# A change to a kernel

A Trainium2 kernel in raw Bass. Each change is traced through the code before it is run; then its result is given, and at the end why.

## The kernel

This version passes the check below. Parts that the changes do not touch are left out, as marked.

~~~python
from contextlib import ExitStack
import concourse.bass as bass
from concourse import mybir
F32 = mybir.dt.float32
F32R = mybir.dt.float32r
BF16 = mybir.dt.bfloat16
U32 = mybir.dt.uint32
ALU = mybir.AluOpType
ACT = mybir.ActivationFunctionType
AX = mybir.AxisListType
P = 128
BATCH = 2
SEQ = 1024
TOK = BATCH * SEQ
CH = 512
NCH = TOK // CH
# ... lines 17 to 19 left out
KH = HID // P
E_IN = 256
EB = E_IN // P
STATES = 16
RANK = 64
TAPS = 4
EXPERTS = 16
INTER = 64
TOPK = 4
PAIRS = EXPERTS // 2
REST = 32
ROUTE_SCALE = 2.5
TILES = TOK // P
HEADS = 16
HD = 64
GROUP = 4
# ... lines 36 to 40 left out
COLS = [slice(ch * CH, (ch + 1) * CH) for ch in range(NCH)]
HALF = [slice(h * CH, (h + 1) * CH) for h in range(2)]
PE_EVENTS = (
# ... lines 44 to 46 left out
    "moe_logits", "moe_turned", "moe_gate", "moe_up", "moe_spread", "moe_down",
    "at_qk", "at_v", "at_scores", "at_best", "at_turned_scores", "at_pv",
    "at_mean", "at_square", "at_turn_mask", "at_turn_shift", "at_out",
)
ACT_EVENTS = (
    "norm_squared", "norm_logs",
# ... lines 53 to 59 stand in the diff
    "consts", "norm_centred", "norm_done", "norm_scaled",
# ... lines 61 to 72 stand in the diff
    "x_load0", "x_load1", "x_load2", "x_load3", "ident_load", "ffn_load", "mamba_load", "moe_load", "attn_load",
    "head_load0", "head_load1", "attn_out_load", "parts_move0", "parts_move1", "mask_move0", "mask_move1",
    "shift_move0", "shift_move1", "den_move",
    "recip_move", "recip_spread", "stores",
# ... lines 77 to 81 left out
        self.eng, self.met = engine, {}
    def wait_ge(self, sem, value):
        if value > self.met.get(sem.name, 0):
            self.eng.wait_ge(sem, value)
            self.met[sem.name] = value
def load_logs(act):
    act.eng.preload_act_table_set("natural_log_exp_and_others")
def products(pe, out, first, last, w, x):
    (w_hi, w_lo), (x_hi, x_lo) = w, x
    pe.eng.matmul(out, w_hi, x_hi, start=first, stop=False)
    pe.eng.matmul(out, w_lo, x_hi, start=False, stop=False)
    return pe.eng.matmul(out, w_hi, x_lo, start=False, stop=last)
def norm_mean(pe, c, ps, src):
    pe.eng.matmul(ps, c.mean_mat[:], src, start=True, stop=True).then_inc(c.sem["norm_mean"])
def norm_centre(dve, c, n, ps, src, dst):
    dve.wait_ge(c.sem["norm_mean"], n + 1)
    dve.eng.tensor_tensor(dst, src, ps, ALU.subtract).then_inc(c.sem["norm_centred"])
def norm_square(act, c, n, dst, inv):
    act.wait_ge(c.sem["norm_centred"], n + 1)
    act.eng.activation(inv, dst, ACT.Square).then_inc(c.sem["norm_squared"])
def norm_variance(pe, c, n, ps, inv):
    pe.wait_ge(c.sem["norm_squared"], n + 1)
    pe.eng.matmul(ps, c.mean_mat[:], inv, start=True, stop=True).then_inc(c.sem["norm_var"])
def norm_inverse(act, c, n, ps, inv, sq):
    logs = c.sem["norm_logs"]
    act.wait_ge(c.sem["norm_var"], n + 1)
    act.eng.activation(inv, ps, ACT.Ln, bias=c.eps[:, 0:1]).then_inc(logs)
    act.wait_ge(logs, 3 * n + 1)
    act.eng.activation(inv, inv, ACT.Exp, scale=-0.5).then_inc(logs)
    act.wait_ge(logs, 3 * n + 2)
    act.eng.activation(sq, inv, ACT.Square).then_inc(logs)
def norm_finish(dve, c, n, ps, dst, inv, sq):
    done = c.sem["norm_done"]
    dve.wait_ge(c.sem["norm_logs"], 3 * n + 3)
    dve.eng.scalar_tensor_tensor(sq, ps, c.eps[:, 0:1], sq, ALU.add, ALU.mult).then_inc(done)
    dve.wait_ge(done, 3 * n + 1)
    dve.eng.scalar_tensor_tensor(sq, sq, 3.0, inv, ALU.subtract, ALU.mult).then_inc(done)
    dve.wait_ge(done, 3 * n + 2)
    dve.eng.scalar_tensor_tensor(dst, dst, -0.5, sq, ALU.mult, ALU.mult).then_inc(done)
# ... lines 121 to 145 left out
def ffn_pe(c, m_, t):
    pe, sem, w = c.pe, c.sem, c.ffn_parts
    n0 = 4 * t
# ... lines 149 to 156 left out
    for first in range(0, NCH, 2):
# ... lines 158 to 170 left out
        for layer, name in enumerate(("h1", "h2")):
            for m in range(KH):
                for j in range(2):
                    hi, lo = m_.parts[layer][j]
                    ps = m_.ps[ffn_bank(first, name, m, j)]
                    ffn_bank_free(pe, c, t, first, name, m, j)
                    for k in range(KH):
                        pe.wait_ge(sem["ffn_lo"], ffn_v(t, first, layer, k, j) + 1)
                        mm = products(pe, ps, k == 0, k == KH - 1,
# ... lines 180 to 192 stand in the diff
            hi, lo = m_.parts[0][j]
            ps = m_.ps[ffn_bank(first, "out", 0, j)]
            ffn_bank_free(pe, c, t, first, "out", 0, j)
            for k in range(KH):
                pe.wait_ge(sem["ffn_lo"], ffn_v(t, first, 2, k, j) + 1)
                mm = products(pe, ps, k == 0, k == KH - 1, [part[:, k, :] for part in w["w3"]],
                              (hi[:, k, :], lo[:, k, :]))
            mm.then_inc(sem["ffn_out"])
    pe.wait_ge(sem["x_ffn"], (t + 1) * NCH)
def ffn_act(c, m_, t):
    act, sem = c.act, c.sem
    n0 = 4 * t
# ... lines 205 to 209 left out
    if t == 0:
        act.wait_ge(sem["ffn_load"], c.ffn_load_count)
        for k, (hi, _) in c.ffn_parts.items():
            act.eng.activation(hi[:], m_.raw[k][:], ACT.Copy).then_inc(sem["ffn_w_hi"])
    for first in range(0, NCH, 2):
        for m in range(KH):
            for j in range(2):
# ... lines 217 to 220 left out
                act.eng.activation(m_.silu[u % FFN_U % 3][:], m_.ps[ffn_bank(first, "gate", m, j)], ACT.Silu,
                                   scale=c.s1[:, m:m + 1]).then_inc(sem["ffn_silu"])
        for layer, (name, s) in enumerate((("h1", c.sh1), ("h2", c.sh2))):
            for m in range(KH):
                for j in range(2):
                    v = ffn_v(t, first, layer + 1, m, j)
                    act.wait_ge(sem["ffn_layer"], ffn_l(t, first, layer, m, j) + 1)
                    act.wait_ge(sem["ffn_lo"], v - 4 + 1)
# ... lines 229 to 238 stand in the diff
    act.wait_ge(sem["x_ffn"], (t + 1) * NCH)
def ffn_dve(c, m_, t):
    dve, sem = c.dve, c.sem
    n0 = 4 * t
    def split_xn(i, ch):
        dve.wait_ge(sem["norm_done"], 3 * (n0 + ch) + 3)
        dve.eng.tensor_copy(m_.xn_hi[:, COLS[ch]], m_.xn[i]).then_inc(sem["ffn_xn_hi"])
        dve.wait_ge(sem["ffn_xn_hi"], t * NCH + ch + 1)
        dve.eng.tensor_tensor(m_.xn_lo[:, COLS[ch]], m_.xn[i], m_.xn_hi[:, COLS[ch]].bitcast(F32),
                              ALU.subtract).then_inc(sem["ffn_xn_lo"])
    def split_hidden(v, j, layer, m):
        hi = m_.parts[layer][j][0]
        dve.eng.tensor_copy(hi[:, m, :], m_.hid[v % FFN_V % 4][:]).then_inc(sem["ffn_hi"])
# ... lines 252 to 259 left out
    if t == 0:
        dve.wait_ge(sem["ffn_load"], c.ffn_load_count)
        dve.eng.tensor_scalar(c.half_s3[:], c.half_s3[:], 0.5, None, ALU.mult).then_inc(sem["ffn_half"])
        for i, (k, (hi, lo)) in enumerate(c.ffn_parts.items()):
            dve.wait_ge(sem["ffn_w_hi"], i + 1)
            dve.eng.tensor_tensor(lo[:], m_.raw[k][:], hi[:].bitcast(F32), ALU.subtract).then_inc(sem["ffn_w_lo"])
        dve.wait_ge(sem["ffn_half"], 1)
        dve.wait_ge(sem["ffn_w_lo"], len(c.ffn_parts))
    for first in range(0, NCH, 2):
        for m in range(KH):
            for j in range(2):
# ... lines 271 to 273 left out
                if v % FFN_V >= 4:
                    dve.wait_ge(sem["ffn_lo"], v - 4 + 1)
                dve.eng.scalar_tensor_tensor(
                    m_.hid[v % FFN_V % 4][:], m_.ps[ffn_bank(first, "up", m, j)], c.s2[:, m:m + 1],
                    m_.silu[u % FFN_U % 3][:], ALU.mult, ALU.mult).then_inc(sem["ffn_prod"])
# ... lines 279 to 282 left out
        for layer in range(2):
            for m in range(KH):
                for j in range(2):
                    v = ffn_v(t, first, layer + 1, m, j)
                    dve.wait_ge(sem["ffn_gelu"], ffn_l(t, first, layer, m, j) + 1)
                    if layer == 1:
                        dve.wait_ge(sem["ffn_layer"], ffn_l(t, first, 0, KH - 1, j) + 1)
                    elif first:
# ... lines 291 to 306 stand in the diff
            ch = first + j
            dve.wait_ge(sem["ffn_out"], t * NCH + ch + 1)
            dve.eng.scalar_tensor_tensor(
                c.x[:, COLS[ch]], m_.ps[ffn_bank(first, "out", 0, j)], c.half_s3[:, 0:1], c.x[:, COLS[ch]],
                ALU.mult, ALU.add).then_inc(sem["x_ffn"])
    dve.wait_ge(sem["x_ffn"], (t + 1) * NCH)
def ffn_pool(c, m_, t):
    pool, sem = c.pool, c.sem
    if t == 0:
        pool.wait_ge(sem["ffn_w_lo"], len(c.ffn_parts))
    def split_hidden(v, j, layer, m):
        hi, lo = m_.parts[layer][j]
        pool.wait_ge(sem["ffn_hi"], v + 1)
        pool.eng.tensor_tensor(lo[:, m, :], m_.hid[v % FFN_V % 4][:], hi[:, m, :].bitcast(F32),
                               ALU.subtract).then_inc(sem["ffn_lo"])
    for first in range(0, NCH, 2):
        for layer in range(3):
# ... lines 324 to 327 left out
def ffn(nc, c, t):
    with ExitStack() as mem:
        def sb(name, shape, dt=F32, where=mem):
            return where.enter_context(nc.sbuf_tensor(f"{name}_{t}", shape, dt))
        m = Core()
        xn = sb("ffn_xn", [P, 2, CH])
        m.xn = [xn[:, j, :] for j in range(2)]
        m.xn_hi = sb("ffn_xn_hi", [P, TOK], F32R)
        m.xn_lo = sb("ffn_xn_lo", [P, TOK], F32R)
        scratch = sb("ffn_scratch", [P, 4, CH])
        m.inv = [scratch[:, 2 * j, :] for j in range(2)]
        m.sq = [scratch[:, 2 * j + 1, :] for j in range(2)]
        m.silu = [sb(f"ffn_silu{i}", [P, CH]) for i in range(3)]
        m.hid = [sb(f"ffn_hid{i}", [P, CH]) for i in range(4)]
        banks = [mem.enter_context(nc.psum_tensor(f"ffn_ps{i}_{t}", [P, CH], F32))[:] for i in range(8)]
# ... lines 343 to 350 left out
        m.parts = [[(sb(f"ffn_hi{layer}{j}", [P, KH, CH], F32R), sb(f"ffn_lo{layer}{j}", [P, KH, CH], F32R))
                    for j in range(2)] for layer in range(2)]
# ... lines 353 to 358 left out
MB_DECAYS, MB_STATES_HELD = 4, 4
# ... lines 360 to 394 left out
def mamba_pe(c, m):
    pe, sem = c.pe, c.sem
    def product(b, p, taps=None):
        kind, eb, h = MB_PREP[b][p]
        ps = mb_bank(m, b, p)
        before = (b, p - (1 if b else 4))
# ... lines 401 to 410 left out
        elif kind == "conv":
            pe.wait_ge(sem["mb_start"], 2 + EB * TAPS)
            pe.wait_ge(sem["mb_x_out"], 4 * b + (1 - eb) * 2 + h + 1)
            for k in taps or range(TAPS):
                mm = pe.eng.matmul(ps, m.conv_diag[:, eb, k, :], m.conv_in[:, eb, k + h * CH:k + (h + 1) * CH],
# ... lines 416 to 418 left out
        elif kind == "rank":
            pe.wait_ge(sem["mb_xs"], 4 * b + 2 * h + 2)
            for e in range(EB):
                mm = pe.eng.matmul(ps, c.x_w[:, e, :], m.xs[b][:, e, HALF[h]], start=(e == 0), stop=(e == EB - 1))
# ... lines 423 to 427 left out
    def spread_b(i):
# ... lines 429 to 435 left out
        for h in range(2):
            mm = pe.eng.matmul(m.b_ps[:, HALF[h]], m.pick[:, n:n + 1].to_broadcast([RANK, P]), m.bc[b][:, HALF[h]],
# ... lines 438 to 449 left out
    def add_to_y(i, h):
        b, eb, n = mb_part(i)
        pe.wait_ge(sem["mb_hc"], i + 1)
# ... lines 453 to 457 left out
        mm = pe.eng.matmul(m.y_ps[:, HALF[h]], c.ident[:], m.state[i % MB_STATES_HELD][:, HALF[h]],
# ... lines 459 to 461 left out
    def project_out(b, h):
# ... lines 463 to 471 left out
        for eb in range(EB):
            mm = pe.eng.matmul(ps, c.out_w[:, eb, :], m.dtx[b][:, eb, HALF[h]], start=(eb == 0), stop=(eb == EB - 1))
        mm.then_inc(sem["mb_out"])
    for ch in range(NCH):
        pe.eng.matmul(m.banks[ch], c.mean_mat[:], c.x[:, COLS[ch]], start=True, stop=True).then_inc(sem["mb_mean"])
    for ch in range(NCH):
# ... lines 478 to 508 left out
    act, sem = c.act, c.sem
# ... lines 510 to 512 left out
        act.eng.activation(m.inv1[ch], m.inv1[ch], ACT.Exp, scale=-0.5).then_inc(logs)
# ... lines 514 to 521 left out
        act.eng.activation(m.inv2[ch], m.inv2[ch], ACT.Exp, scale=-0.5).then_inc(logs)
        act.wait_ge(logs, 3 * ch + 2)
        act.eng.activation(m.sq2[ch], m.inv2[ch], ACT.Square, scale=(1.0 + EPS) ** 0.5).then_inc(logs)
# ... lines 525 to 563 left out
        act.eng.activation(m.e_neg, m.e_neg, ACT.Exp, scale=-1.0).then_inc(logs)
# ... lines 565 to 567 left out
        act.eng.activation(m.log1p, m.e_neg, ACT.Ln, bias=1.0).then_inc(logs)
# ... lines 569 to 571 left out
            act.wait_ge(sem["mb_hc"], i - 2)
# ... lines 573 to 586 left out
    for ch in range(NCH):
# ... lines 588 to 590 left out
    for ch in range(3):
# ... lines 592 to 609 left out
    for ch in range(2, NCH):
# ... lines 611 to 654 left out
    dve, sem = c.dve, c.sem
# ... lines 656 to 692 left out
        ch = 2 * b + h
# ... lines 694 to 700 left out
    for ch in range(NCH):
# ... lines 702 to 709 left out
    for ch in range(2):
# ... lines 711 to 720 left out
    for ch in range(2, NCH):
# ... lines 722 to 741 left out
    for ch in range(2, NCH):
# ... lines 743 to 748 left out
            dve.wait_ge(sem["mb_dtx"], b * EB + eb)
# ... lines 750 to 758 left out
            dve.wait_ge(sem["mb_soft"], 3 * (b1 * EB + eb1))
# ... lines 760 to 777 left out
def mamba_pool(c, m):
    pool, sem = c.pool, c.sem
    soft = sem["mb_soft"]
    for i in range(MB_ITEMS):
# ... lines 782 to 787 left out
                                   ALU.mult).then_inc(sem["mb_dtx"])
        pool.wait_ge(sem["mb_scan"], i + 1)
        pool.wait_ge(sem["mb_c_out"], 2 * i + 2)
        pool.eng.tensor_tensor(m.state[i % MB_STATES_HELD], m.state[i % MB_STATES_HELD], m.c_sb[i % 3],
                               ALU.mult).then_inc(sem["mb_hc"])
        if i - 1 in MB_SOFTPLUS_TICK:
# ... lines 794 to 797 left out
            pool.eng.tensor_scalar(m.dtx[b][:, eb, :], m.e_neg, 1.0, -1.0, ALU.add, ALU.add).then_inc(soft)
        if i - 2 in MB_SOFTPLUS_TICK:
# ... lines 800 to 802 left out
            pool.eng.tensor_tensor(m.dtx[b][:, eb, :], m.e_neg, m.dtx[b][:, eb, :], ALU.subtract).then_inc(soft)
        if i - 3 in MB_SOFTPLUS_TICK:
# ... lines 805 to 808 left out
            pool.eng.tensor_tensor(m.log1p, m.log1p, m.dtx[b][:, eb, :], ALU.add).then_inc(soft)
    pool.wait_ge(sem["x_mamba"], NCH)
def mamba(nc, c):
    with ExitStack() as mem:
        def sb(name, shape, dt=F32):
            return mem.enter_context(nc.sbuf_tensor(name, shape, dt))
# ... lines 815 to 818 left out
        m.xn = sb("mb_xn", [P, TOK])
# ... lines 820 to 837 left out
        tiles = [mem.enter_context(nc.psum_tensor(f"mb_{k}_ps", [P, 2 * CH], F32)) for k in ("y", "c", "b", "u")]
        m.banks = [tile[:, HALF[h]] for tile in tiles for h in range(2)]
        m.y_ps, _, m.b_ps, m.u_ps = tiles
        m.c_ps = m.banks[2]
        mamba_pe(c, m)
        mamba_act(c, m)
        mamba_dve(c, m)
        mamba_pool(c, m)
MOE_G = NCH * (PAIRS + 1)
MOE_W = ("gate_in", "up_in", "experts_w2", "shared_in", "shared_w2")
# ... lines 848 to 855 stand in the diff
    if g == 0:
        return 0, 1, 4
    if g == 1:
        return 2, 3, 5
    return take % 6, (take + 1) % 6, (take + 2) % 6
def moe_bank_free(pe, c, t, take):
# ... lines 862 to 867 stand in the diff
    else:
        g = take // 3
        while 3 * g - g // (PAIRS + 1) > take:
            g -= 1
        while 3 * (g + 1) - (g + 1) // (PAIRS + 1) <= take:
            g += 1
        kind = ("gate", "up", "spread")[take - (3 * g - g // (PAIRS + 1))]
    if kind == "gate":
        pe.wait_ge(c.sem["moe_silu"], g0 + g + 1)
    else:
        ch, p = divmod(g, PAIRS + 1)
        if p == PAIRS:
            pe.wait_ge(c.sem["moe_prod"], g0 + g + 1)
        elif kind == "up":
# ... lines 882 to 887 stand in the diff
    for ch in range(NCH):
# ... lines 889 to 900 stand in the diff
        if p == PAIRS:
            rows = slice(0, INTER)
            w_gate = [w[:, 0:INTER] for w in m.parts["shared_in"]]
            w_up = [w[:, INTER:2 * INTER] for w in m.parts["shared_in"]]
        else:
            rows = slice(0, P)
            w_gate = [w[:, p, :] for w in m.parts["gate_in"]]
# ... lines 908 to 922 stand in the diff
    def expert_out(g):
        ch, p = divmod(g, PAIRS + 1)
        rows = slice(0, INTER if p == PAIRS else P)
        w = m.parts["shared_w2"] if p == PAIRS else [w[:, p, :] for w in m.parts["experts_w2"]]
# ... lines 927 to 946 stand in the diff
        expert_out(g)
    pe.wait_ge(sem["x_moe"], (t + 1) * NCH)
def moe_act(c, m, t):
# ... lines 950 to 1038 stand in the diff
        gate_bank, up_bank, spread_bank = moe_banks(g)
        prod, silu = m.prod[g % 3][rows, :], m.silu[g % 3][rows, :]
        dve.wait_ge(sem["moe_up"], g0 + g + 1)
        dve.wait_ge(sem["moe_silu"], g0 + g + 1)
        if g >= 3:
            dve.wait_ge(sem["moe_lo"], g0 + g - 3 + 1)
        if p == PAIRS:
            dve.eng.scalar_tensor_tensor(prod, m.ring[up_bank][rows, :], 0.5, silu,
                                         ALU.mult, ALU.mult).then_inc(sem["moe_prod"])
        else:
            i = (t * NCH + ch) * PAIRS + p
            dve.eng.tensor_tensor(prod, silu, m.ring[up_bank], ALU.mult).then_inc(sem["moe_mult"])
# ... lines 1051 to 1077 stand in the diff
        def sb(name, shape, dt=F32):
            return mem.enter_context(nc.sbuf_tensor(f"{name}_{t}", shape, dt))
        m = Core()
        m.xn = sb("moe_xn", [P, TOK])
        m.xn_hi = sb("moe_xn_hi", [P, TOK], F32R)
        m.xn_lo = sb("moe_xn_lo", [P, TOK], F32R)
        scratch = sb("moe_scratch", [P, 2, TOK])
        m.inv = [scratch[:, 0, COLS[ch]] for ch in range(NCH)]
        m.sq = [scratch[:, 1, COLS[ch]] for ch in range(NCH)]
        m.scores = sb("moe_scores", [P, TILES, EXPERTS])
        m.biased = sb("moe_biased", [P, TILES, EXPERTS])
        m.scores_flat = m.scores[:].rearrange("p t e -> p (t e)")
        m.biased_flat = m.biased[:].rearrange("p t e -> p (t e)")
# ... lines 1091 to 1101 stand in the diff
        m.loads = {k: sb(f"moe_{k}", shape) for k, shape in MOE_LOADS.items()}
        m.weights = {k: m.loads[k] for k in MOE_W}
        if t == 0:
            c.sp.wait_ge(c.sem["x_ffn"], 2 * NCH)
        else:
            c.sp.wait_ge(c.sem["x_attn"], NH // 2)
        for k, tile in m.loads.items():
# ... lines 1109 to 1116 stand in the diff
        moe_pool(c, m, t)
AT_FIRST, AT_LAST = -BLK * 2, BLK * (NH - 1) + BLK * 5
STATS = 7
SHIFT_ROW, MASK_ROW = 0, 32
CROSS, MAIN = 0, 1
# ... lines 1122 to 1165 left out
    sem = c.sem
# ... lines 1167 to 1188 left out
    for ch in range(NCH):
        norm_mean(pe, c, m.banks[ch], c.x[:, COLS[ch]])
    for ch in range(NCH):
# ... lines 1192 to 1195 left out
    act, sem = c.act, c.sem
    load_logs(act)
    for ch in range(NCH):
        norm_square(act, c, 12 + ch, m.xn[:, COLS[ch]], m.inv[ch])
    for ch in range(NCH):
# ... lines 1201 to 1203 left out
    for ch in range(NCH):
        act.wait_ge(sem["norm_done"], 3 * (12 + ch) + 3)
# ... lines 1206 to 1209 left out
    dve, sem = c.dve, c.sem
    for ch in range(NCH):
        norm_centre(dve, c, 12 + ch, m.banks[ch], c.x[:, COLS[ch]], m.xn[:, COLS[ch]])
    for ch in range(NCH):
        norm_finish(dve, c, 12 + ch, m.banks[4 + ch], m.xn[:, COLS[ch]], m.inv[ch], m.sq[ch])
    for ch in range(NCH):
# ... lines 1216 to 1228 left out
def split_head_weights(c, m, h):
    pool, sem = c.pool, c.sem
    hi, lo = m.head_w[h % 2]
# ... lines 1232 to 1237 left out
    pool, sem = c.pool, c.sem
    pool.wait_ge(sem["x_moe"], NCH)
# ... lines 1240 to 1254 left out
    sp, sem = c.sp, c.sem
    sp.wait_ge(sem["x_moe"], NCH)
# ... lines 1257 to 1260 left out
def attention_sp(c, m):
    sp, sem = c.sp, c.sem
# ... lines 1263 to 1266 left out
    def move_parts(h):
# ... lines 1268 to 1272 left out
        zeros = m.zeros[:]
# ... lines 1274 to 1277 left out
        hi, lo = m.qk_hi[:].bitcast(F32), m.qk_lo[:].bitcast(F32)
# ... lines 1279 to 1317 left out
def attention_pe(c, m):
    pe, sem = c.pe, c.sem
    def slot(kind, h, k=0):
        return m.ps[m.slot_no[kind, h, k] % 3]
    def project(h):
        hi, lo = (w[:].rearrange("p a d -> p (a d)") for w in m.head_w[h % 2])
# ... lines 1324 to 1326 left out
        for hf in range(2):
            tok = slice(h // HEADS * SEQ + hf * CH, h // HEADS * SEQ + (hf + 1) * CH)
            for n, (w, x) in enumerate(((hi, m.xn_hi), (lo, m.xn_hi), (hi, m.xn_lo))):
                mm = pe.eng.matmul(ps[:, HALF[hf]], w, x[:, tok], start=(n == 0), stop=(n == 2))
        mm.then_inc(sem["at_qk"])
    def values(g, part):
        b, first = g * GROUP // HEADS, g * GROUP % HEADS
        ps = slot("values", g, part)
        cols = slice(first * HD, (first + GROUP) * HD)
# ... lines 1336 to 1338 left out
        for i in range(BLK // 2):
            blk = part * (BLK // 2) + i
            tok = slice(b * SEQ + blk * P, b * SEQ + (blk + 1) * P)
            for n, (x, w) in enumerate(((m.xn_hi, m.wv_hi), (m.xn_lo, m.wv_hi), (m.xn_hi, m.wv_lo))):
                mm = pe.eng.matmul(ps[:, i * width:(i + 1) * width], x[:, tok], w[:, cols], start=(n == 0), stop=(n == 2))
        mm.then_inc(sem["at_v"])
    def scores(h, blk):
        q, k = m.Q[h % SLOTS], m.K[h % SLOTS]
        ps = slot("scores", h, blk)
        rows = slice(blk * P, (blk + 1) * P)
# ... lines 1349 to 1352 left out
        for hf in range(2):
            mm = pe.eng.matmul(ps[:, HALF[hf]], q[:, MAIN, rows], k[:, MAIN, HALF[hf]], start=False, stop=True)
# ... lines 1355 to 1370 left out
    def best(h, blk):
# ... lines 1372 to 1375 left out
        for hf in range(2):
            mm = pe.eng.matmul(ps[:, HALF[hf]], q[:, MAIN, blk * P:(blk + 1) * P], k[:, MAIN, HALF[hf]],
# ... lines 1378 to 1397 left out
    def weigh(h, blk):
        e = h * BLK + blk
        g, i = h // GROUP, h % GROUP
        with_ones = m.v_hi[:, blk, i, :, :]
        pe.wait_ge(sem["at_hi"], e + 1)
        pe.wait_ge(sem["at_v_ones"], 1)
        pe.wait_ge(sem["at_v_lo"], 2 * g + 1 + blk // (BLK // 2))
        if blk == 0 and h:
            pe.wait_ge(sem["at_pv_out"], h)
        for hf in range(2):
            pe.eng.matmul(m.pv_ps[:, HALF[hf]], with_ones, m.e_hi[e % 3][:, HALF[hf]], start=(blk == 0), stop=False)
        for hf in range(2):
            pe.eng.matmul(m.pv_ps[0:HD, HALF[hf]], m.v_lo[:, blk, i, :], m.e_hi[e % 3][:, HALF[hf]],
                          start=False, stop=False)
        pe.wait_ge(sem["at_lo"], e + 1)
        for hf in range(2):
            mm = pe.eng.matmul(m.pv_ps[:, HALF[hf]], with_ones, m.e_lo[e % 3][:, HALF[hf]],
                               start=False, stop=(blk == BLK - 1))
        mm.then_inc(sem["at_pv"])
# ... lines 1417 to 1450 left out
def attention_act(c, m):
    act, sem = c.act, c.sem
    def slot(kind, h, k=0):
# ... lines 1454 to 1504 left out
def attention_dve(c, m):
    dve, sem = c.dve, c.sem
    stats = sem["at_stats"]
    def slot(kind, h, k=0):
# ... lines 1509 to 1572 left out
    for t in range(AT_FIRST, AT_LAST):
# ... lines 1574 to 1582 left out
        if (h := pair_due(t - 1)) is not None:
            pair, b = h % HEADS // 2, h // HEADS
            cols = slice(b * SEQ, (b + 1) * SEQ)
# ... lines 1586 to 1614 left out
    pool, sem = c.pool, c.sem
# ... lines 1616 to 1645 left out
def attention(nc, c):
    with ExitStack() as mem:
        def sb(name, shape, dt=F32, where=mem):
            return where.enter_context(nc.sbuf_tensor(name, shape, dt))
# ... lines 1650 to 1655 left out
        m.xn_hi = sb("at_xn_hi", [P, TOK], F32R)
        m.xn_lo = sb("at_xn_lo", [P, TOK], F32R)
        m.Q = [sb(f"at_q_{i}", [P, 2, SEQ], F32R) for i in range(SLOTS)]
        m.K = [sb(f"at_k_{i}", [P, 2, SEQ], F32R) for i in range(SLOTS)]
        m.zeros = sb("at_zeros", [1, SEQ])
        m.v_hi = sb("at_v_hi", [P, BLK, GROUP, 2, HD], F32R)
        with ExitStack() as early:
# ... lines 1663 to 1667 left out
            m.banks = [early.enter_context(nc.psum_tensor(f"at_nps{i}", [P, CH], F32))[:] for i in range(8)]
# ... lines 1669 to 1695 left out
        m.pv_ps = mem.enter_context(nc.psum_tensor("at_pv_ps", [P, 2 * CH], F32))
        m.ps = [mem.enter_context(nc.psum_tensor(f"at_ps{i}", [P, 2 * CH], F32)) for i in range(3)]
# ... lines 1698 to 1703 left out
def build(nc, a, out):
    c = Core()
    with ExitStack() as mem:
        def sb(name, shape, dt=F32, where=mem):
            return where.enter_context(nc.sbuf_tensor(name, shape, dt))
        c.sem = {name: mem.enter_context(nc.semaphore(name))
# ... lines 1710 to 1716 stand in the diff
        c.ident = sb("ident", [P, P])
        c.eps = sb("eps", [P, 1])
        c.neg_big = sb("neg_big", [P, 1])
        for ch in range(NCH):
            nc.sync.dma_start(c.x[:, COLS[ch]], a["x"][:, COLS[ch]]).then_inc(c.sem[f"x_load{ch}"], 16)
        nc.scalar.dma_start(c.ident[:], a["ident"]).then_inc(c.sem["ident_load"], 16)
# ... lines 1723 to 1731 left out
        for engine in (c.pe, c.act, c.dve):
# ... lines 1733 to 1737 left out
            c.ffn_parts = {k: tuple(sb(f"{k}_{part}", shape, F32R, early) for part in ("hi", "lo"))
                           for k, shape in shapes.items()}
# ... lines 1740 to 1767 left out
        for ch in range(NCH):
            c.sp.wait_ge(c.sem["x_moe"], NCH + ch + 1)
# ... lines 1770 to 1773 left out
        c.sp.wait_ge(c.sem["moe_load"], 16 * len(MOE_LOADS) * 2)
# ... lines 1775 to 1783 left out
def laid_out(v):
    import numpy as np
    def blocks(w, k):
        return np.ascontiguousarray(w.reshape(k, P, -1).transpose(1, 0, 2))
    def cols(w, k):
        return np.ascontiguousarray(w.reshape(k, P).T)
    T = lambda w: np.ascontiguousarray(w.T)
    L0, F, L1, M = "L0_attn_", "L0_ffn_", "L1_attn_", "L1_ffn_"
    w13 = v[M + "w13"].reshape(PAIRS, 2, 2, INTER, P)
    x_w = v[L0 + "x_proj_w"]
# ... lines 1794 to 1800 stand in the diff
    return {
        "x": T(v[L0 + "hidden_states"].reshape(TOK, P)),
        "ident": np.eye(P, dtype=np.float32),
        "w1": T(v[F + "w1_w"]), "w2": T(v[F + "w2_w"]),
        "s1": cols(v[F + "w1_s"], KH), "s2": cols(v[F + "w2_s"], KH),
        "h1": blocks(T(v[F + "h1_w"]), KH), "sh1": cols(v[F + "h1_s"], KH),
        "h2": blocks(T(v[F + "h2_w"]), KH), "sh2": cols(v[F + "h2_s"], KH),
# ... lines 1808 to 1822 left out
        "gate_b": np.ascontiguousarray(np.broadcast_to(np.tile(v[M + "gate_b"], TOK // P), (P, TOK // P * EXPERTS))),
# ... lines 1824 to 1840 left out
~~~

## The check

Each version is built for the chip and then run in the instruction-level simulator with its race detector on. The run must end, and the outputs must be finite and agree with the reference within bounds. A version can fail by a data race, a semaphore race, a deadlock, NaN or inf, wrong values, a read of memory that it has not written, or a refusal by the build. The simulator fills memory that was never written with NaN and refuses most reads of bytes that still belong to an earlier tile.

## Change 1, to the kernel above

~~~diff
--- before.py
+++ after.py
@@ -53,7 +53,7 @@
     "ffn_w_hi", "ffn_silu", "ffn_gelu",
     "mb_exp_a", "mb_squared", "mb_norm1_ln", "mb_norm1_logs", "mb_norm2_logs", "mb_x_out", "mb_gate_out", "mb_sigmoid", "mb_conv_out",
     "mb_xs", "mb_bc_round", "mb_low", "mb_z_out", "mb_logs", "mb_c_out", "mb_decay",
-    "moe_w_hi", "moe_xn_hi", "moe_scores", "moe_silu", "moe_comb_hi",
+    "moe_w_hi", "moe_xn_hi", "moe_scores", "moe_silu", "moe_comb_hi", "moe_hi",
     "at_wv_hi", "at_xn_hi", "at_qk_hi", "at_v_hi", "at_sum", "at_dev", "at_exp", "at_pv_out",
 )
 DVE_EVENTS = (
@@ -61,12 +61,12 @@
     "ffn_half", "ffn_w_lo", "ffn_xn_hi", "ffn_xn_lo", "ffn_prod", "ffn_hi", "x_ffn",
     "mb_pick", "mb_start", "mb_centred", "mb_pad", "mb_norm1", "mb_norm1_var", "mb_norm2", "mb_xn", "x_residual", "mb_conv_dve", "mb_bc",
     "mb_log1p", "mb_dt", "mb_first_dtx", "mb_input", "mb_scan", "mb_skip", "mb_gated", "x_mamba",
-    "moe_start", "moe_w_lo", "moe_route", "moe_comb_lo", "moe_mult", "moe_prod", "moe_hi", "x_moe",
+    "moe_start", "moe_first_xn_lo", "moe_route", "moe_comb_lo", "moe_mult", "moe_prod", "x_moe",
     "at_xn_lo", "at_ones", "at_qk_lo", "at_v_lo", "at_diag", "at_stats", "at_best_out", "at_mask", "at_shift", "at_hi",
     "at_recip", "x_attn",
 )
 POOL_EVENTS = (
-    "ffn_lo", "mb_soft", "mb_dtx", "mb_hc", "moe_xn_lo", "moe_lo",
+    "ffn_lo", "mb_soft", "mb_dtx", "mb_hc", "moe_pair_rows", "moe_w_lo", "moe_xn_lo", "moe_lo",
     "at_wv_lo", "at_v_ones", "at_spare", "at_w_hi", "at_w_lo", "at_lo", "at_norm",
 )
 DMA_EVENTS = (
@@ -180,13 +180,13 @@
                                       [part[:, k, m * P:(m + 1) * P] for part in w[name]], (hi[:, k, :], lo[:, k, :]))
                     mm.then_inc(sem["ffn_layer"])
                     slot = m * 2 + j
-                    if layer == 1 and first + 2 < NCH and slot == 0:
+                    if layer == 0 and first + 2 < NCH and slot == 0:
                         for i in range(2):
                             if t == 0:
                                 pe.wait_ge(sem[f"x_load{first + 2 + i}"], 16)
                             pe.wait_ge(sem["norm_done"], 3 * (n0 + first + i) + 1)
                             norm_mean(pe, c, m_.norm_ps[i], c.x[:, COLS[first + 2 + i]])
-                    if layer == 1 and first + 2 < NCH and slot == 3:
+                    if layer == 0 and first + 2 < NCH and slot == 1:
                         for i in range(2):
                             norm_variance(pe, c, n0 + first + 2 + i, m_.norm_ps[i], m_.inv[i])
         for j in range(2):
@@ -229,10 +229,10 @@
                     act.eng.activation(m_.hid[v % FFN_V % 4][:], m_.ps[ffn_bank(first, name, m, j)], ACT.Gelu,
                                        scale=s[:, m:m + 1]).then_inc(sem["ffn_gelu"])
                     slot = m * 2 + j
-                    if layer == 1 and first + 2 < NCH and slot == 2:
+                    if layer == 0 and first + 2 < NCH and slot == 0:
                         for i in range(2):
                             norm_square(act, c, n0 + first + 2 + i, m_.xn[i], m_.inv[i])
-                    if layer == 1 and first + 2 < NCH and slot == 4:
+                    if layer == 0 and first + 2 < NCH and slot == 1:
                         load_logs(act)
                         for i in range(2):
                             norm_inverse(act, c, n0 + first + 2 + i, m_.norm_ps[i], m_.inv[i], m_.sq[i])
@@ -291,16 +291,16 @@
                         dve.wait_ge(sem["ffn_layer"], ffn_l(t, first - 2, 1, KH - 1, j) + 1)
                     split_hidden(v, j, 1 - layer, m)
                     slot = m * 2 + j
-                    if layer == 1 and first + 2 < NCH and slot == 1:
+                    if layer == 0 and first + 2 < NCH and slot == 0:
                         for i in range(2):
                             if t == 0:
                                 dve.wait_ge(sem[f"x_load{first + 2 + i}"], 16)
                             dve.wait_ge(sem["ffn_xn_lo"], t * NCH + first + i + 1)
                             norm_centre(dve, c, n0 + first + 2 + i, m_.norm_ps[i], c.x[:, COLS[first + 2 + i]], m_.xn[i])
-                    if layer == 1 and first + 2 < NCH and slot == 5:
+                    if layer == 0 and first + 2 < NCH and slot == 3:
                         for i in range(2):
                             norm_finish(dve, c, n0 + first + 2 + i, m_.norm_ps[i], m_.xn[i], m_.inv[i], m_.sq[i])
-                    if layer == 1 and first + 2 < NCH and slot == 6:
+                    if layer == 0 and first + 2 < NCH and slot == 4:
                         for i in range(2):
                             split_xn(i, first + 2 + i)
         for j in range(2):
@@ -848,8 +848,11 @@
 MOE_LOADS = {
     "gate_w": (P, EXPERTS), "gate_in": (P, PAIRS, P), "up_in": (P, PAIRS, P), "experts_w2": (P, PAIRS, P),
     "shared_in": (P, 2 * INTER), "shared_w2": (INTER, P), "gate_b": (P, TILES * EXPERTS), "expert_no": (P, EXPERTS),
-    "pair_rows": (REST + EXPERTS, PAIRS, P),
+    "pair_rows": (P, PAIRS, P),
 }
+CT = TILES // NCH
+MOE_ROUTE = 2 * CT + 9
+MOE_SCORES_AT, MOE_ROUTE_AT, MOE_TURN_AT = 2, 3, 6
 def moe_banks(g):
     ch, p = divmod(g, PAIRS + 1)
     take = 3 * g - ch
@@ -862,6 +865,8 @@
     take -= 6
     g0 = t * MOE_G
     if take < 0:
+        if take >= -4:
+            pe.wait_ge(c.sem["norm_done"], 3 * (8 + 8 * t + take + 4) + 1)
         return
     if take < 6:
         kind, g = (("gate", 0), ("up", 0), ("gate", 1), ("up", 1), ("spread", 0), ("spread", 1))[take]
@@ -882,6 +887,9 @@
             pe.wait_ge(c.sem["moe_mult"], t * NCH * PAIRS + ch * PAIRS + p + 1)
         else:
             pe.wait_ge(c.sem["moe_prod"], g0 + g + 1)
+def moe_turn_due(g):
+    ch, p = divmod(g, PAIRS + 1)
+    return ch + 1 if p == MOE_TURN_AT and ch + 1 < NCH else None
 def moe_pe(c, m, t):
     pe, sem = c.pe, c.sem
     n0 = 8 + 8 * t
@@ -889,12 +897,13 @@
         norm_mean(pe, c, m.banks[ch], c.x[:, COLS[ch]])
     for ch in range(NCH):
         norm_variance(pe, c, n0 + ch, m.banks[4 + ch], m.inv[ch])
-    pe.wait_ge(sem["moe_load"], 16 * len(MOE_LOADS) * (t + 1))
-    pe.wait_ge(sem["norm_done"], 3 * (n0 + NCH - 1) + 3)
-    for i in range(TILES):
-        mm = pe.eng.matmul(m.logits_ps[:, i * EXPERTS:(i + 1) * EXPERTS], m.xn[:, i * P:(i + 1) * P], m.loads["gate_w"][:],
-                           start=True, stop=True)
-    mm.then_inc(sem["moe_logits"])
+    def logits(ch):
+        pe.wait_ge(sem["moe_load"], 16 * len(MOE_LOADS) * (t + 1))
+        pe.wait_ge(sem["norm_done"], 3 * (n0 + ch) + 3)
+        for i in range(ch * CT, (ch + 1) * CT):
+            mm = pe.eng.matmul(m.logits_ps[min(ch, 1)][:, i * EXPERTS:(i + 1) * EXPERTS], m.xn[:, i * P:(i + 1) * P],
+                               m.loads["gate_w"][:], start=True, stop=True)
+        mm.then_inc(sem["moe_logits"])
     def expert_in(g):
         ch, p = divmod(g, PAIRS + 1)
         x = (m.xn_hi[:, COLS[ch]], m.xn_lo[:, COLS[ch]])
@@ -908,15 +917,28 @@
             w_up = [w[:, p, :] for w in m.parts["up_in"]]
         gate_bank, up_bank, _ = moe_banks(g)
         take = 2 * g if g < 2 else 3 * g - ch
-        pe.wait_ge(sem["moe_w_lo"], len(MOE_W) * (t + 1))
-        pe.wait_ge(sem["moe_xn_lo"], t * NCH + ch + 1)
+        pe.wait_ge(sem["moe_w_lo"], len(MOE_W) * t + (4 if p == PAIRS else 2))
+        if ch:
+            pe.wait_ge(sem["moe_xn_lo"], t * (NCH - 1) + ch)
+        else:
+            pe.wait_ge(sem["moe_first_xn_lo"], t + 1)
         moe_bank_free(pe, c, t, take)
         products(pe, m.ring[gate_bank][rows, :], True, True, w_gate, x).then_inc(sem["moe_gate"])
         moe_bank_free(pe, c, t, take + 1)
         products(pe, m.ring[up_bank][rows, :], True, True, w_up, x).then_inc(sem["moe_up"])
+    def turn(ch):
+        pe.wait_ge(sem["moe_route"], MOE_ROUTE * (NCH * t + ch + 1))
+        if ch < 2:
+            pe.wait_ge(sem["moe_scores"], 2 * t + ch + 1)
+        else:
+            pe.wait_ge(sem["x_moe"], t * NCH + ch - 1)
+        for i in range(CT):
+            mm = pe.eng.transpose(m.banks[ch % 2][:, i * P:(i + 1) * P], m.comb[:, ch * CT + i, :], c.ident[:])
+        mm.then_inc(sem["moe_turned"])
     def spread(g):
         ch, p = divmod(g, PAIRS + 1)
-        pe.wait_ge(sem["moe_comb_lo"], t * NCH + NCH)
+        pe.wait_ge(sem["moe_pair_rows"], t + 1)
+        pe.wait_ge(sem["moe_comb_lo"], t * NCH + ch + 1)
         moe_bank_free(pe, c, t, 4 + g if g < 2 else 3 * g - ch + 2)
         pe.eng.matmul(m.ring[moe_banks(g)[2]], m.pair_rows[:, p, :], m.comb_t[:, COLS[ch]],
                       start=True, stop=True).then_inc(sem["moe_spread"])
@@ -927,20 +949,25 @@
         hi, lo = m.hid[g % 5]
         if p == 0 and ch >= 2:
             pe.wait_ge(sem["x_moe"], t * NCH + ch - 2 + 1)
+        pe.wait_ge(sem["moe_w_lo"], len(MOE_W) * t + (5 if p == PAIRS else 3))
+        pe.wait_ge(sem["moe_comb_lo"], t * NCH + ch + 1)
         pe.wait_ge(sem["moe_lo"], t * MOE_G + g + 1)
         products(pe, m.banks[ch % 2], p == 0, p == PAIRS, [part[rows] for part in w],
                  (hi[rows, :], lo[rows, :])).then_inc(sem["moe_down"])
+    logits(0)
     expert_in(0)
     expert_in(1)
-    pe.wait_ge(sem["moe_route"], c.moe_route_count * (t + 1))
-    for i in range(TILES):
-        pe.eng.transpose(m.banks[i // 4][0:REST + EXPERTS, (i % 4) * P:(i % 4 + 1) * P], m.comb[:, i, :],
-                         c.ident[:]).then_inc(sem["moe_turned"])
+    logits(1)
+    logits(2)
+    turn(0)
+    logits(3)
     for g in range(MOE_G):
         if g >= 2:
             expert_in(g)
         if g % (PAIRS + 1) < PAIRS:
             spread(g)
+        if (ch := moe_turn_due(g)) is not None:
+            turn(ch)
         if g >= 2:
             expert_out(g - 2)
     for g in range(MOE_G - 2, MOE_G):
@@ -950,89 +977,128 @@
     act, sem = c.act, c.sem
     n0 = 8 + 8 * t
     g0 = t * MOE_G
-    load_logs(act)
-    for ch in range(NCH):
-        norm_square(act, c, n0 + ch, m.xn[:, COLS[ch]], m.inv[ch])
-    for ch in range(NCH):
-        norm_inverse(act, c, n0 + ch, m.banks[4 + ch], m.inv[ch], m.sq[ch])
-    act.wait_ge(sem["moe_load"], 16 * len(MOE_LOADS) * (t + 1))
-    for k in MOE_W:
+    def split_weights(i):
+        k = MOE_W[i]
+        act.wait_ge(sem["moe_load"], 16 * len(MOE_LOADS) * (t + 1))
         act.eng.activation(m.parts[k][0][:], m.weights[k][:], ACT.Copy).then_inc(sem["moe_w_hi"])
-    for ch in range(NCH):
+    def round_xn(ch):
         act.wait_ge(sem["norm_done"], 3 * (n0 + ch) + 3)
         act.eng.activation(m.xn_hi[:, COLS[ch]], m.xn[:, COLS[ch]], ACT.Copy).then_inc(sem["moe_xn_hi"])
-    act.wait_ge(sem["moe_logits"], t + 1)
-    act.eng.activation(m.scores_flat, m.logits_ps, ACT.Sigmoid).then_inc(sem["moe_scores"])
     def silu(g):
         rows = slice(0, INTER if g % (PAIRS + 1) == PAIRS else P)
         act.wait_ge(sem["moe_gate"], g0 + g + 1)
         if g >= 3:
             act.wait_ge(sem["moe_prod"], g0 + g - 3 + 1)
         act.eng.activation(m.silu[g % 3][rows, :], m.ring[moe_banks(g)[0]][rows, :], ACT.Silu).then_inc(sem["moe_silu"])
-    silu(0)
-    silu(1)
+    def round_hidden(g):
+        rows = slice(0, INTER if g % (PAIRS + 1) == PAIRS else P)
+        act.wait_ge(sem["moe_prod"], g0 + g + 1)
+        if g >= 5:
+            act.wait_ge(sem["moe_down"], g0 + g - 5 + 1)
+        act.eng.activation(m.hid[g % 5][0][rows, :], m.prod[g % 3][rows, :], ACT.Copy).then_inc(sem["moe_hi"])
+    def turned_out(ch):
+        act.wait_ge(sem["moe_turned"], t * NCH + ch + 1)
+        act.eng.activation(m.comb_t[:, COLS[ch]], m.banks[ch % 2], ACT.Copy).then_inc(sem["moe_comb_hi"])
+    load_logs(act)
     for ch in range(NCH):
-        act.wait_ge(sem["moe_turned"], t * TILES + (ch + 1) * 4)
-        act.eng.activation(m.comb_t[:, COLS[ch]], m.banks[ch][0:REST + EXPERTS, :], ACT.Copy).then_inc(sem["moe_comb_hi"])
-    for g in range(2, MOE_G):
+        norm_square(act, c, n0 + ch, m.xn[:, COLS[ch]], m.inv[ch])
+    norm_inverse(act, c, n0, m.banks[4], m.inv[0], m.sq[0])
+    for i in range(2):
+        split_weights(i)
+    round_xn(0)
+    for ch in range(1, NCH):
+        norm_inverse(act, c, n0 + ch, m.banks[4 + ch], m.inv[ch], m.sq[ch])
+    act.wait_ge(sem["moe_logits"], NCH * t + 1)
+    act.eng.activation(m.scores_flat[:, 0:CT * EXPERTS], m.logits_ps[0][:, 0:CT * EXPERTS],
+                       ACT.Sigmoid).then_inc(sem["moe_scores"])
+    for i in range(2, len(MOE_W)):
+        split_weights(i)
+    for g in range(2):
         silu(g)
+    for ch in range(1, NCH):
+        round_xn(ch)
+    turned_out(0)
+    for g in range(MOE_G):
+        if g >= 2:
+            silu(g)
+        if g >= 1:
+            round_hidden(g - 1)
+        if g == MOE_SCORES_AT:
+            act.wait_ge(sem["moe_logits"], NCH * (t + 1))
+            act.eng.activation(m.scores_flat[:, CT * EXPERTS:], m.logits_ps[1][:, CT * EXPERTS:],
+                               ACT.Sigmoid).then_inc(sem["moe_scores"])
+        if (ch := moe_turn_due(g)) is not None:
+            turned_out(ch)
+    round_hidden(MOE_G - 1)
     act.wait_ge(sem["x_moe"], (t + 1) * NCH)
 def moe_dve(c, m, t):
     dve, sem = c.dve, c.sem
     n0 = 8 + 8 * t
     g0 = t * MOE_G
-    dve.eng.memset(m.comb[:], 0.0).then_inc(sem["moe_start"])
-    for ch in range(NCH):
-        norm_centre(dve, c, n0 + ch, m.banks[ch], c.x[:, COLS[ch]], m.xn[:, COLS[ch]])
-    for ch in range(NCH):
+    route = sem["moe_route"]
+    def finish(ch):
         norm_finish(dve, c, n0 + ch, m.banks[4 + ch], m.xn[:, COLS[ch]], m.inv[ch], m.sq[ch])
-    dve.wait_ge(sem["moe_load"], 16 * len(MOE_LOADS) * (t + 1))
-    dve.eng.tensor_copy(m.pair_rows[:], m.loads["pair_rows"][:]).then_inc(sem["moe_start"])
-    for i, k in enumerate(MOE_W):
-        hi, lo = m.parts[k]
-        dve.wait_ge(sem["moe_w_hi"], len(MOE_W) * t + i + 1)
-        dve.eng.tensor_tensor(lo[:], m.weights[k][:], hi[:].bitcast(F32), ALU.subtract).then_inc(sem["moe_w_lo"])
-    route, r = sem["moe_route"], c.moe_route_count * t
-    dve.wait_ge(sem["moe_scores"], t + 1)
-    dve.eng.tensor_tensor(m.biased_flat, m.scores_flat, m.loads["gate_b"][:], ALU.add).then_inc(route)
-    dve.wait_ge(route, r + 1)
-    for i in range(TILES):
-        dve.eng.max(m.top[:, i, :], m.biased[:, i, :]).then_inc(route)
-    dve.wait_ge(route, r + 1 + TILES)
-    for i in range(TILES):
-        dve.eng.max_index(m.top_at[:, i, :], m.top[:, i, :], m.biased[:, i, :]).then_inc(route)
-    r += 1 + 2 * TILES
-    dve.wait_ge(route, r)
-    dve.eng.tensor_copy(m.top_f[:], m.top_at[:, :, 0:TOPK]).then_inc(route)
-    dve.wait_ge(route, r + 1)
-    dve.eng.tensor_tensor(
-        m.hits[:],
-        m.loads["expert_no"][:].rearrange("p (a e k) -> p a e k", a=1, k=1).to_broadcast([P, TILES, EXPERTS, TOPK]),
-        m.top_f[:].rearrange("p t (a k) -> p t a k", a=1).to_broadcast([P, TILES, EXPERTS, TOPK]),
-        ALU.is_equal).then_inc(route)
-    dve.wait_ge(route, r + 2)
-    dve.eng.tensor_reduce(m.biased[:], m.hits[:], AX.X, ALU.add).then_inc(route)
-    dve.wait_ge(route, r + 3)
-    dve.eng.tensor_tensor(m.biased[:], m.biased[:], m.scores[:], ALU.mult).then_inc(route)
-    dve.wait_ge(route, r + 4)
-    dve.eng.tensor_reduce(m.total[:], m.biased[:], AX.X, ALU.add).then_inc(route)
-    dve.wait_ge(route, r + 5)
-    dve.eng.reciprocal(m.total[:], m.total[:]).then_inc(route)
-    dve.wait_ge(route, r + 6)
-    dve.wait_ge(sem["moe_start"], 2 * t + 2)
-    for start in (0, REST):
-        dve.eng.scalar_tensor_tensor(
-            m.comb[:, :, start:start + EXPERTS], m.biased[:], 0.5 * ROUTE_SCALE,
-            m.total[:].rearrange("p (t a) -> p t a", a=1).to_broadcast([P, TILES, EXPERTS]),
-            ALU.mult, ALU.mult).then_inc(route)
-    for ch in range(NCH):
+    def find_top(ch):
+        r = MOE_ROUTE * (NCH * t + ch)
+        tiles = slice(ch * CT, (ch + 1) * CT)
+        dve.wait_ge(sem["moe_load"], 16 * len(MOE_LOADS) * (t + 1))
+        dve.wait_ge(sem["moe_scores"], 2 * t + min(ch, 1) + 1)
+        cols = slice(ch * CT * EXPERTS, (ch + 1) * CT * EXPERTS)
+        dve.eng.tensor_tensor(m.biased_flat[:, cols], m.scores_flat[:, cols], m.loads["gate_b"][:, cols],
+                              ALU.add).then_inc(route)
+        dve.wait_ge(route, r + 1)
+        for i in range(ch * CT, (ch + 1) * CT):
+            dve.eng.max(m.top[:, i, :], m.biased[:, i, :]).then_inc(route)
+        dve.wait_ge(route, r + 1 + CT)
+        for i in range(ch * CT, (ch + 1) * CT):
+            dve.eng.max_index(m.top_at[:, i, :], m.top[:, i, :], m.biased[:, i, :]).then_inc(route)
+        dve.wait_ge(route, r + 1 + 2 * CT)
+        dve.eng.tensor_copy(m.top_f[:, tiles, :], m.top_at[:, tiles, 0:TOPK]).then_inc(route)
+    def weigh(ch):
+        r = MOE_ROUTE * (NCH * t + ch) + 2 * CT
+        tiles = slice(ch * CT, (ch + 1) * CT)
+        dve.wait_ge(route, r + 2)
+        dve.eng.tensor_tensor(
+            m.hits[:],
+            m.loads["expert_no"][:].rearrange("p (a e k) -> p a e k", a=1, k=1).to_broadcast([P, CT, EXPERTS, TOPK]),
+            m.top_f[:, tiles, :].rearrange("p t (a k) -> p t a k", a=1).to_broadcast([P, CT, EXPERTS, TOPK]),
+            ALU.is_equal).then_inc(route)
+        dve.wait_ge(route, r + 3)
+        dve.eng.tensor_reduce(m.biased[:, tiles, :], m.hits[:], AX.X, ALU.add).then_inc(route)
+        dve.wait_ge(route, r + 4)
+        dve.eng.tensor_tensor(m.biased[:, tiles, :], m.biased[:, tiles, :], m.scores[:, tiles, :], ALU.mult).then_inc(route)
+        dve.wait_ge(route, r + 5)
+        dve.eng.tensor_reduce(m.total[:, tiles], m.biased[:, tiles, :], AX.X, ALU.add).then_inc(route)
+        dve.wait_ge(route, r + 6)
+        dve.eng.reciprocal(m.total[:, tiles], m.total[:, tiles]).then_inc(route)
+        dve.wait_ge(route, r + 7)
+        dve.wait_ge(sem["moe_start"], t + 1)
+        for start in (0, REST):
+            dve.eng.scalar_tensor_tensor(
+                m.comb[:, tiles, start:start + EXPERTS], m.biased[:, tiles, :], 0.5 * ROUTE_SCALE,
+                m.total[:, tiles].rearrange("p (t a) -> p t a", a=1).to_broadcast([P, CT, EXPERTS]),
+                ALU.mult, ALU.mult).then_inc(route)
+    def rest_of_turned(ch):
         dve.wait_ge(sem["moe_comb_hi"], t * NCH + ch + 1)
-        dve.eng.tensor_tensor(m.comb_t[REST:REST + EXPERTS, COLS[ch]], m.banks[ch][REST:REST + EXPERTS, :],
+        dve.eng.tensor_tensor(m.comb_t[REST:REST + EXPERTS, COLS[ch]], m.banks[ch % 2][REST:REST + EXPERTS, :],
                               m.comb_t[REST:REST + EXPERTS, COLS[ch]].bitcast(F32),
                               ALU.subtract).then_inc(sem["moe_comb_lo"])
     def add_out(ch):
         dve.wait_ge(sem["moe_down"], g0 + (ch + 1) * (PAIRS + 1))
         dve.eng.tensor_tensor(c.x[:, COLS[ch]], c.x[:, COLS[ch]], m.banks[ch % 2], ALU.add).then_inc(sem["x_moe"])
+    for ch in range(NCH):
+        norm_centre(dve, c, n0 + ch, m.banks[ch], c.x[:, COLS[ch]], m.xn[:, COLS[ch]])
+    dve.eng.memset(m.comb[:], 0.0).then_inc(sem["moe_start"])
+    finish(0)
+    dve.wait_ge(sem["moe_xn_hi"], NCH * t + 1)
+    dve.eng.tensor_tensor(m.xn_lo[:, COLS[0]], m.xn[:, COLS[0]], m.xn_hi[:, COLS[0]].bitcast(F32),
+                          ALU.subtract).then_inc(sem["moe_first_xn_lo"])
+    finish(1)
+    finish(2)
+    find_top(0)
+    weigh(0)
+    finish(3)
+    rest_of_turned(0)
     for g in range(MOE_G):
         ch, p = divmod(g, PAIRS + 1)
         rows = slice(0, INTER if p == PAIRS else P)
@@ -1051,27 +1117,40 @@
             dve.wait_ge(sem["moe_mult"], i + 1)
             dve.wait_ge(sem["moe_spread"], i + 1)
             dve.eng.tensor_tensor(prod, prod, m.ring[spread_bank], ALU.mult).then_inc(sem["moe_prod"])
-        dve.wait_ge(sem["moe_prod"], g0 + g + 1)
-        if g >= 5:
-            dve.wait_ge(sem["moe_down"], g0 + g - 5 + 1)
-        dve.eng.tensor_copy(m.hid[g % 5][0][rows, :], prod).then_inc(sem["moe_hi"])
         if p == 1 and ch:
             add_out(ch - 1)
+        if p == MOE_ROUTE_AT and ch + 1 < NCH:
+            find_top(ch + 1)
+        if p == MOE_ROUTE_AT + 1 and ch + 1 < NCH:
+            weigh(ch + 1)
+        if p == MOE_TURN_AT + 1 and ch + 1 < NCH:
+            rest_of_turned(ch + 1)
     add_out(NCH - 1)
     dve.wait_ge(sem["x_moe"], (t + 1) * NCH)
 def moe_pool(c, m, t):
     pool, sem = c.pool, c.sem
     g0 = t * MOE_G
-    for ch in range(NCH):
-        pool.wait_ge(sem["moe_xn_hi"], t * NCH + ch + 1)
-        pool.eng.tensor_tensor(m.xn_lo[:, COLS[ch]], m.xn[:, COLS[ch]], m.xn_hi[:, COLS[ch]].bitcast(F32),
-                               ALU.subtract).then_inc(sem["moe_xn_lo"])
+    def split_weights(i):
+        hi, lo = m.parts[MOE_W[i]]
+        pool.wait_ge(sem["moe_w_hi"], len(MOE_W) * t + i + 1)
+        pool.eng.tensor_tensor(lo[:], m.weights[MOE_W[i]][:], hi[:].bitcast(F32), ALU.subtract).then_inc(sem["moe_w_lo"])
+    pool.wait_ge(sem["moe_load"], 16 * len(MOE_LOADS) * (t + 1))
+    pool.eng.tensor_copy(m.pair_rows[:], m.loads["pair_rows"][:]).then_inc(sem["moe_pair_rows"])
+    for i in range(len(MOE_W)):
+        split_weights(i)
+    pool.wait_ge(sem["moe_pair_rows"], t + 1)
+    pool.wait_ge(sem["moe_w_lo"], len(MOE_W) * (t + 1))
     for g in range(MOE_G):
         rows = slice(0, INTER if g % (PAIRS + 1) == PAIRS else P)
         hi, lo = m.hid[g % 5]
         pool.wait_ge(sem["moe_hi"], g0 + g + 1)
         pool.eng.tensor_tensor(lo[rows, :], m.prod[g % 3][rows, :], hi[rows, :].bitcast(F32),
                                ALU.subtract).then_inc(sem["moe_lo"])
+        if g + 1 < NCH:
+            ch = g + 1
+            pool.wait_ge(sem["moe_xn_hi"], t * NCH + ch + 1)
+            pool.eng.tensor_tensor(m.xn_lo[:, COLS[ch]], m.xn[:, COLS[ch]], m.xn_hi[:, COLS[ch]].bitcast(F32),
+                                   ALU.subtract).then_inc(sem["moe_xn_lo"])
     pool.wait_ge(sem["x_moe"], (t + 1) * NCH)
 def moe(nc, c, t):
     with ExitStack() as mem:
@@ -1091,11 +1170,11 @@
         m.top = sb("moe_top", [P, TILES, 8])
         m.top_at = sb("moe_top_at", [P, TILES, 8], U32)
         m.top_f = sb("moe_top_f", [P, TILES, TOPK])
-        m.hits = sb("moe_hits", [P, TILES, EXPERTS, TOPK])
+        m.hits = sb("moe_hits", [P, CT, EXPERTS, TOPK])
         m.total = sb("moe_total", [P, TILES])
-        m.comb = sb("moe_comb", [P, TILES, REST + EXPERTS])
-        m.comb_t = sb("moe_comb_t", [REST + EXPERTS, TOK], F32R)
-        m.pair_rows = sb("moe_pair_rows_r", [REST + EXPERTS, PAIRS, P], F32R)
+        m.comb = sb("moe_comb", [P, TILES, P])
+        m.comb_t = sb("moe_comb_t", [P, TOK], F32R)
+        m.pair_rows = sb("moe_pair_rows_r", [P, PAIRS, P], F32R)
         m.silu = [sb(f"moe_silu{i}", [P, CH]) for i in range(3)]
         m.prod = [sb(f"moe_prod{i}", [P, CH]) for i in range(3)]
         m.hid = [(sb(f"moe_hid_hi{i}", [P, CH], F32R), sb(f"moe_hid_lo{i}", [P, CH], F32R)) for i in range(5)]
@@ -1109,8 +1188,8 @@
             c.sp.eng.dma_start(tile[:], c.dram[k]).then_inc(c.sem["moe_load"], 16)
         m.parts = {k: tuple(sb(f"moe_{k}_{part}", m.weights[k].shape, F32R) for part in ("hi", "lo")) for k in MOE_W}
         m.banks = [mem.enter_context(nc.psum_tensor(f"moe_ps{i}_{t}", [P, CH], F32))[:] for i in range(8)]
-        m.logits_ps = m.banks[0][:, 0:TILES * EXPERTS]
-        m.ring = m.banks[4:8] + m.banks[2:4]
+        m.logits_ps = [bank[:, 0:TILES * EXPERTS] for bank in m.banks[0:2]]
+        m.ring = m.banks[2:8]
         moe_pe(c, m, t)
         moe_act(c, m, t)
         moe_dve(c, m, t)
@@ -1710,7 +1789,6 @@
                  for name in (*PE_EVENTS, *ACT_EVENTS, *DVE_EVENTS, *POOL_EVENTS, *DMA_EVENTS)}
         c.pe, c.act, c.dve, c.pool, c.sp = (Seat(e) for e in (nc.tensor, nc.scalar, nc.vector, nc.gpsimd, nc.sync))
         c.dram = a
-        c.moe_route_count = 1 + 2 * TILES + 6 + 2
         c.x = sb("x", [P, TOK])
         c.mean_mat = sb("mean_mat", [P, P])
         c.ones_bf = sb("ones_bf", [P, P], BF16)
@@ -1794,7 +1872,7 @@
     bc = x_w[:, RANK:]
     one = np.float32(1.0)
     pick = np.tile(np.eye(2 * STATES, dtype=np.float32), (2, 1))
-    pair_rows = np.zeros((REST + EXPERTS, PAIRS, P), np.float32)
+    pair_rows = np.zeros((P, PAIRS, P), np.float32)
     for p in range(PAIRS):
         pair_rows[[2 * p, REST + 2 * p], p, :INTER] = one
         pair_rows[[2 * p + 1, REST + 2 * p + 1], p, INTER:] = one
~~~

### Trace

1. Hunks in order.
 - Events: `moe_hi` becomes an ACT name, `moe_w_lo` a POOL name; `moe_first_xn_lo` and `moe_pair_rows` are new.
 - FFN PE/ACT/DVE: the norm of chunks first+2, first+3 moves from layer 1 to layer 0 (slots 0,1 / 0,1 / 0,3,4).
 - Constants: CT=4, MOE_ROUTE=17, `pair_rows` has 128 rows.
 - `moe_bank_free`: waits for takes 2..5 on `norm_done`.
 - `moe_pe`: per-chunk `logits`, `turn`, finer waits.
 - `moe_act`: `round_hidden`, `turned_out`, two sigmoids.
 - `moe_dve`: per-chunk routing; weight splits and hidden rounding leave it.
 - `moe_pool`: `pair_rows` copy, weight splits, xn_lo of chunks 1..3.
 - Allocation: `hits` shrinks, `comb` and `comb_t` widen; logits in banks 0,1; ring = banks 2..7.

2. FFN: does the earlier norm cycle? PE after layer 0 slot 0 waits `norm_done` of the previous chunk, already reached, then issues both means. DVE slot 0 needs gelu 0, then centres; ACT slot 0 squares after gelu 0. PE slot 1 issues its products before `norm_variance`, so gelu 1 can run, then `norm_inverse`. DVE finishes at slot 3 and splits at slot 4. Every producer is issued before its waiter.
 `m_.xn[i]` is overwritten only after `ffn_xn_lo` t*NCH+first+i+1. The assignment of `norm_ps` and `ffn_bank` is left out; the printed release of `norm_ps` is `norm_done` alone, which looks like banks kept for the norm, but it cannot be confirmed.

3. Route counts. `find_top` increments 1+4+4+1=10. `weigh` increments hits, reduce, mult, total, reciprocal and two combines=7. The total is 17. Waits in `weigh`, with r=base+8: r+2=10 for `top_f`, then 11, 12, 13, 14, and r+7=15 for the reciprocal. `turn(ch)` waits 17*(4t+ch+1). `hits` is now shared by chunks: could chunk 1 overwrite it too soon? The reduce of chunk 0 is counted 12, and chunk 1 first waits base+10=27, which every chunk 0 operation precedes. Shapes are [P,4,16,4] on both inputs and the output.

4. Banks at the start. Means use 0..3, variances 4..7. Take 0 writes ring[0]=bank 2 and take 1 bank 3 with no new wait. Were the centres of chunks 2 and 3 finished? PE itself passed `pe.wait_ge(c.sem["norm_squared"], n + 1)` for all four chunks, and each square waited for its centre. That closes banks 0..3.
 Take 2 gives -4, so 3*n0+1 for bank 4; take 3 gives chunk 1 and bank 5; takes 4 and 5 (spreads 0,1) give chunks 2,3 and banks 6,7. Each value marks the DVE read of that variance, which itself follows ACT's Ln through `norm_logs`.

5. Banks 0 and 1 afterwards. `logits(0)` is in bank 0, `logits(1..3)` in bank 1, columns 64..255. The first sigmoid reads columns 0..63 of bank 0 after `moe_logits` 4t+1; the second waits 4t+4 and reads 64..255, all written.
 - `turn(0)` fills bank 0 after `moe_scores` 2t+1.
 - `turn(1)` fills bank 1 after 2t+2, the second sigmoid.
 - `turn(2)` at g=15 waits `x_moe` 4t+1, so `add_out(0)` has read bank 0.
 - `turn(3)` at g=24 waits 4t+2, after `add_out(1)`.
 
 Expert accumulation into the bank waits `moe_comb_lo` t*4+ch+1, which follows ACT's copy and DVE's read. The PSUM page of the Trainium skill makes any two engines in one bank and quadrant at once an error; ACT and DVE here are separated by `moe_comb_hi`.

6. Prologue order, is there a cycle? PE: logits 0, in 0, in 1, logits 1, 2, turn 0, logits 3.
 In 0 needs `moe_w_lo` 2 (Pool after ACT splits 0,1) and `moe_first_xn_lo` (DVE after ACT's round 0, itself after finish 0). In 1 needs finish 1's first operation. Logits 2 needs finish 2, before `find_top(0)` on DVE. `find_top(0)` needs the first sigmoid, which needs only logits 0 and ACT's inverses. Turn 0 needs `weigh(0)`; logits 3 needs finish 3, placed after it.
 ACT's round 3 waits for finish 3, which needs no later ACT item. `rest_of_turned(0)` waits `turned_out(0)`, reached after silu 0,1. No cycle appears.

7. Loop, g=2..10.
 - ACT at g=2: silu 2, round 1, second sigmoid; logits 3 was issued before the loop.
 - DVE at g=3 does `find_top(1)`, at g=4 `weigh(1)`.
 - PE at g=6 first needs spread bank take 14, so prod 4, which precedes `weigh(1)`; then turn 1.
 - ACT at g=6: silu 6, round 5 (needs down 0, issued at PE g=2), `turned_out(1)`.
 - DVE at g=7: prod 7 needs PE's g=7, then `rest_of_turned(1)`.
 - PE spread 9 waits `moe_comb_lo` 2, reached at DVE g=7.
 - DVE at g=10 adds chunk 0 after down 8, issued by PE at g=10 once ACT's round 8 and Pool's lo 8 run.
 
 Chunks 1 and 2 repeat this at g=15 and g=24. At the end, `round_hidden(35)` feeds Pool, then PE's last two outputs and `add_out(3)`.

8. Buffers with a moved writer. `prod[g%3]`: DVE's next write waits `moe_lo` g-3, which follows ACT's `moe_hi`, so both readers are covered. `hid[g%5][0]`: ACT waits `moe_down` g-5; Pool's lo follows `moe_hi`. The removed DVE wait on `moe_prod` guarded only the moved copy; ACT now has `act.wait_ge(sem["moe_prod"], g0 + g + 1)`.
 xn_lo: DVE writes chunk 0; Pool's g=0,1,2 write chunks 1..3, 3 per t, matching `t * (NCH - 1) + ch`.
 Weights: gate and up need 2, experts_w2 3, shared_in 4, shared_w2 5, in MOE_W order.

9. Widened operands. `comb` is zeroed whole under `moe_start` before the combines. Four 128-column transposes fill all 512 columns and 128 rows of the bank, so `turned_out` reads nothing unwritten. Rows 16..31 and 48..127 are zero in `comb_t` and in `pair_rows`, so K=128 adds zeros. The lo rows start at partition 32. Pool's copy of `pair_rows` is SBUF to SBUF; Pool touches no PSUM, as the skill's PSUM page requires. Space: `comb` grows 5 KiB per partition and `hits` shrinks 3 KiB, a net 2 KiB.

10. Second pass, t=1: `norm_done` base 16, `moe_scores` 3 and 4, `moe_turned` 5..8, `moe_start` 2 all match their increments. Each semaphore named has one incrementing engine, or waits only on the full DMA count.

11. Weighing. No fault follows from the printed lines. The riskiest new access is `turn(ch)` reusing accumulation banks, closed by `pe.wait_ge(sem["x_moe"], t * NCH + ch - 1)` and by the `moe_comb_lo` wait in `expert_out`. The unseen FFN bank map leaves some doubt. The forecast is a pass.

Verdict before the run: it passes the check (chance of passing: 83 in 100).

### Result

The version passed the check.

## Why change 1 passed

A near version failed with a data race:

~~~text
PsumBankConflict: PSUM bank conflict (core 0): PE WRITE(moe_ps5_0) and the earlier DVE READ(moe_ps5_0) both use PSUM bank 5, partitions 0-31, and nothing orders them: the earlier instruction is DVE instruction #408 and engine PE is only synchronized with DVE instructions through #407.
[cut]
~~~

From that version to this one:

~~~diff
--- before.py
+++ after.py
@@ -866,4 +866,6 @@
     g0 = t * MOE_G
     if take < 0:
+        if take >= -4:
+            pe.wait_ge(c.sem["norm_done"], 3 * (8 + 8 * t + take + 4) + 1)
         return
     if take < 6:
@@ -1188,5 +1190,5 @@
         m.banks = [mem.enter_context(nc.psum_tensor(f"moe_ps{i}_{t}", [P, CH], F32))[:] for i in range(8)]
         m.logits_ps = [bank[:, 0:TILES * EXPERTS] for bank in m.banks[0:2]]
-        m.ring = m.banks[4:8] + m.banks[2:4]
+        m.ring = m.banks[2:8]
         moe_pe(c, m, t)
         moe_act(c, m, t)
~~~

The change removes `pe.wait_ge(sem["norm_done"], 3 * (n0 + NCH - 1) + 3)`, which in the kernel before it kept every expert write behind all four variance reads. After it, PE starts `expert_in(0)` behind `logits(0)` and `moe_first_xn_lo`, while DVE may still be in `finish(1)`, reading bank 5.

In the near version `m.banks[4:8] + m.banks[2:4]` puts take 1, the up product of g=0, in bank 5 with no wait of its own. The message names that bank: PE is synchronized through DVE #407, and the read is #408. Likely #407 is the `moe_first_xn_lo` subtract and #408 the first operation of `finish(1)`, its neighbour in program order.

Here `m.ring = m.banks[2:8]` sends takes 0 and 1 to banks 2 and 3, whose centring reads precede the squares PE already awaited. Takes 2 to 5 use banks 4 to 7, each behind `3 * (8 + 8 * t + take + 4) + 1`, the DVE read of that bank's variance. Either edit alone would leave a write to bank 5 unguarded (not run).

The rule, that two engines need an order on one bank and quadrant, is in the message and on the Trainium skill's PSUM page.

On a chip. No chip run of this version is shown, and a pass in the simulator leaves that open.

The trace in hindsight. The forecast was right, and step 4 decided it: banks 2 and 3 closed through `norm_squared`, banks 4 to 7 through `norm_done`. Step 11 named `turn(ch)` as the riskiest access; the near run puts the tight spot in step 4's banks.

One false step. Step 6: the first sigmoid "needs only logits 0 and ACT's inverses". In ACT order it also stands behind `split_weights` 0 and 1 and `round_xn(0)`; these wait for `moe_load` and `norm_done` 3*n0+3, as `logits(0)` does, so no cycle follows.

The FFN bank map in step 2 rested on left-out lines; the pass settles that doubt for the simulator only.

To carry over. When one wait for all chunks is split into per-chunk waits, list each PSUM bank's last reader and check that the first new write to that bank waits for that reader, including the first takes of a ring that have no free-bank wait.
